# A change to a kernel

A Trainium2 kernel in raw Bass. Each change is traced through the code before it is run; then its result is given, and at the end why.

## The inputs

From the reference program:

~~~python
kernel_name = 'mk_gnn_preln_d1_gnn_r8_7d2c9c'
~~~

The reference program's inputs, by name, type and shape:

~~~text
x: float32 [6250, 128]
src: int32 [100000]
dst: int32 [100000]
edge_type_8: int32 [100000]
node_type_8: int32 [6250]
L0_gnn_Wk: float32 [2, 8, 128, 128]
L0_gnn_Wq: float32 [2, 8, 128, 128]
L0_gnn_Wv: float32 [2, 8, 128, 128]
L0_gnn_Wa: float32 [2, 8, 128, 128]
L0_gnn_pri: float32 [2, 8, 8]
L0_gnn_Watt: float32 [2, 8, 8, 16, 16]
L0_gnn_Wmsg: float32 [2, 8, 8, 16, 16]
L0_gnn_skip: float32 [2, 8]
L0_gnn_ln_g: float32 [2, 128]
L0_gnn_ln_b: float32 [2, 128]
L0_gnn_Wff: float32 [128, 128]
L0_gnn_bff: float32 [128]
~~~

## The kernel

This version passes the check below. Parts that the changes do not touch are left out, as marked.

~~~python
import concourse.bass as bass
from concourse import mybir
from contextlib import ExitStack
F32 = mybir.dt.float32
BF16 = mybir.dt.bfloat16
I32 = mybir.dt.int32
ALU = mybir.AluOpType
ACT = mybir.ActivationFunctionType
AX = mybir.AxisListType
P = 128
N = 6250
E = 100000
D = 128
H = 8
HS = D // H
TN = 8
R = 8
L = 2
# ... lines 19 to 22 left out
G = 14
GH = G * H
B = 56
# ... lines 26 to 32 left out
BIG = 1e30
# ... lines 34 to 44 left out
def constants(nc, sb, sem, weights):
# ... lines 46 to 54 left out
    c["row"] = sb("row_iota", [P, P])
    c["before"] = sb("before", [P, P])
    c["ones"] = sb("ones", [P, P])
    c["tile_mask"] = sb("tile_mask", [GH, G])
    c["head_of_row"] = sb("head_of_row", [GH, H])
    c["head_of_feature"] = sb("head_of_feature", [H, D])
# ... lines 61 to 63 left out
    with nc.sbuf_tensor("iota_i", [P, P], I32) as iota_i, nc.Block() as block:
        @block.gpsimd
        def _(pool):
            g = nc.gpsimd
            g.memset(c["ones"][:, :], 1.0).then_inc(made, 1)
# ... lines 69 to 71 left out
            one = c["ones"]
            g.affine_select(out=c["ident"][:, :], in_=one[:, :], compare_op=ALU.is_equal, fill=0.0, base=0,
# ... lines 74 to 76 left out
            g.affine_select(out=c["head_of_feature"][:, :], in_=one[0:H, :], compare_op=ALU.is_ge, fill=0.0,
                            base=0, pattern=[[1, D]], channel_multiplier=-HS).then_inc(made, 1)
            g.affine_select(out=c["tile_mask"][:, :], in_=one[0:GH, 0:G], compare_op=ALU.is_ge, fill=0.0,
                            base=0, pattern=[[-H, G]], channel_multiplier=1).then_inc(made, 1)
# ... lines 81 to 83 left out
            g.affine_select(out=c["tile_mask"][:, :], in_=c["tile_mask"][:, :], compare_op=ALU.is_ge,
                            fill=0.0, base=H - 1, pattern=[[H, G]], channel_multiplier=-1).then_inc(made, 1)
        @block.vector
        def _(dve):
            dve.wait_ge(made, 9)
            nc.vector.tensor_copy(c["number"][:, :], c["number_i"][:, :]).then_inc(copied, 1)
            nc.vector.tensor_copy(c["row"][:, :], iota_i[:, :]).then_inc(copied, 1)
            nc.vector.tensor_copy(c["type_iota"][:, :], iota_i[:, 0:TN]).then_inc(copied, 1)
            nc.vector.tensor_reduce(c["head_of_row"][:, :],
                                    c["ident"][0:GH, 0:GH].rearrange("p (g h) -> p h g", h=H),
# ... lines 94 to 101 left out
def edge_lists(nc, c, sem, x, ntype, dst, src, etype, edge_dst, edge_key, unsorted, tab, scratch, weights):
# ... lines 103 to 106 left out
    with ExitStack() as st:
        sb = lambda n, sh, d=F32: st.enter_context(nc.sbuf_tensor(n, sh, d))
        pb = lambda n, sh: st.enter_context(nc.psum_tensor(n, sh, F32))
# ... lines 110 to 115 left out
        ends_, size, tiles_, upto, shift_ = (sb(f"l_{n}", [P, TN]) for n in ("ends", "size", "tiles", "upto", "shift"))
# ... lines 117 to 126 left out
        with nc.Block() as block:
            @block.sync
            def _(sp):
# ... lines 130 to 146 left out
                sp.dma_start(scratch["q"][0:NP, :].rearrange("(p t) d -> p t d", t=NT), blank_q[:, :, :].to_broadcast([P, NT, D])).then_inc(s["stored"], 16)
                sp.wait_ge(s["stored"], 64)
            @block.vector
            def _(dve):
# ... lines 151 to 156 left out
                def per_kind(a):
                    return a[:, :].rearrange("p (k o) -> p k o", o=1).to_broadcast([P, TN, NT])
# ... lines 159 to 169 left out
                then(v.tensor_copy(tab["row_b"][:, :], c["row"][:, :]))
# ... lines 171 to 177 left out
                then(v.tensor_tensor(one_of[:, :, :], kind_of[:, :].rearrange("p (o t) -> p o t", o=1).to_broadcast([P, TN, NT]),
                                     per_kind(c["type_iota"]), ALU.is_equal))
# ... lines 180 to 190 left out
                then(v.tensor_tensor_scan(upto[:, :], tiles_[:, :], tiles_[:, :], 0.0, ALU.add, ALU.max))
                then(v.tensor_tensor(shift_[:, :], upto[:, :], tiles_[:, :], ALU.subtract))
# ... lines 193 to 199 left out
                then(v.tensor_scalar(astray[:, :], kind_of[:, :], float(TN), AWAY, ALU.is_equal, ALU.mult))
# ... lines 201 to 206 left out
                then(v.tensor_tensor(tab["at_place"][:, :, :], tab["row_b"][:, :].rearrange("p (o e) -> p o e", o=1).to_broadcast([P, NT, P]),
                                     place_lo[:, :].rearrange("p (t o) -> p t o", o=1).to_broadcast([P, NT, P]), ALU.is_equal))
                then(v.tensor_tensor(tab["in_tile"][:, :, :], tab["row_b"][:, 0:TT].rearrange("p (o e) -> p o e", o=1).to_broadcast([P, NT, TT]),
                                     place_hi[:, :].rearrange("p (t o) -> p t o", o=1).to_broadcast([P, NT, TT]), ALU.is_equal))
                then(v.tensor_scalar(hi_of[:, :], c["row"][:, 0:NT], float(NOWHERE), None, ALU.subtract))
                then(v.tensor_scalar(lo_of[:, :], hi_of[:, :], 0.0, c["number"][:, 0:1], ALU.mult, ALU.add))
                for n, a in enumerate((hi_of, lo_of)):
                    then(v.tensor_tensor(numbers[:, :, n, :], tab["in_tile"][:, :, :],
                                         a[:, :].rearrange("p (t o) -> p t o", o=1).to_broadcast([P, NT, TT]), ALU.mult))
# ... lines 216 to 219 left out
                then(v.tensor_copy(tile_n[:, :], c["row"][:, 0:TT]))
                then(v.tensor_tensor(reached[:, :, :], tile_n[:, :].rearrange("p (t o) -> p t o", o=1).to_broadcast([P, TT, TN]),
                                     upto[:, :].rearrange("p (o k) -> p o k", o=1).to_broadcast([P, TT, TN]), ALU.is_ge))
# ... lines 223 to 225 left out
                then(v.tensor_tensor(tab["type"][:, :, :], kind[:, :].rearrange("p (t o) -> p t o", o=1).to_broadcast([P, TT, TN]),
                                     c["type_iota"][:, :].rearrange("p (o k) -> p o k", o=1).to_broadcast([P, TT, TN]), ALU.is_equal))
# ... lines 228 to 234 left out
            def _(pe):
# ... lines 236 to 241 left out
                t.matmul(ps_all[:, 0:TN * NT], c["ones"][:, :], kinds, start=True, stop=True).then_inc(s["pe"], 1)
# ... lines 243 to 251 left out
            def _(act):
                act.wait_ge(s["filled"], 7 + 2 * L)
                with nc.allow_non_contiguous_dma(reason="small weights, once"):
                    for l in range(L):
                        for i, name in enumerate(("Watt", "Wmsg")):
                            for hd in range(H):
# ... lines 258 to 260 left out
                        for hd in range(H):
                            nc.scalar.dma_start(c["pri"][l][hd * HS:(hd + 1) * HS, :],
                                                weights["pri"][l, hd:hd + 1, :].to_broadcast([HS, R])).then_inc(c["relations_in"], 16)
                        nc.scalar.dma_start(c["skip"][l][:, :], weights["skip"][l:l + 1, :].to_broadcast([P, TN])).then_inc(c["relations_in"], 16)
# ... lines 265 to 270 left out
def edge_sort(nc, c, sem, edge_dst, edge_key, unsorted, slots):
    s = Signals(sem, "sort")
    C1, C2 = 10, 6
    with ExitStack() as st:
        sb = lambda n, sh, d=F32: st.enter_context(nc.sbuf_tensor(f"s_{n}", sh, d))
        dst, key = sb("dst", [P, T], I32), sb("key", [P, T], I32)
        dstf, number = sb("dstf", [P, T]), sb("number", [P, T])
        after, diag, same = sb("after", [P, P]), sb("diag", [P, P]), sb("same", [P, P])
        zero, count, run = sb("zero", [P, NT]), sb("count", [P, NT]), sb("run", [P, NT])
        col, rank, total, held, place = (sb(n, [P, 1]) for n in ("col", "rank", "total", "held", "place"))
# ... lines 281 to 289 left out
        with nc.Block() as block:
# ... lines 291 to 303 left out
            def _(dve):
                v = nc.vector
                def chain(at):
# ... lines 307 to 313 left out
                with where_unsorted(dve):
                    then = chain(0)
                    then(v.memset(zero[:, :], 0.0))
                    then(v.tensor_tensor(after[:, :], c["ones"][:, :], c["before"][:, :], ALU.subtract))
# ... lines 318 to 320 left out
                    with dve.Fori(0, T) as t:
                        dve.wait_ge(s["go"], t * 3 + 1)
                        then = chain(t * C1 + 4)
# ... lines 324 to 327 left out
                        then(v.tensor_scalar(same[:, :], ps[:, :], col[:, 0:1], None, ALU.is_equal))
                        then(v.reduce_sum(total[:, :], same[:, :], axis=AX.X))
                        then(v.tensor_tensor(same[:, :], same[:, :], after[:, :], ALU.mult))
                        then(v.reduce_sum(rank[:, :], same[:, :], axis=AX.X))
# ... lines 332 to 334 left out
                        then(v.tensor_tensor(total[:, :], total[:, :], held[:, :], ALU.add), wait=False)
                    then = chain(4 + T * C1)
# ... lines 337 to 341 left out
                    with dve.Fori(0, T) as t:
                        dve.wait_ge(s["go"], (t + T) * 3 + 2)
                        then = chain(t * C2 + (4 + T * C1 + 3))
# ... lines 345 to 353 left out
            def _(pe):
                with where_unsorted(pe):
                    with pe.Fori(0, T) as t:
                        pe.wait_ge(s["dv"], t * C1 + 7)
                        nc.tensor.matmul(ps[:, :], c["ones"][:, :], diag[:, :], start=True, stop=True).then_inc(s["pe"], 1)
                    pe.wait_ge(s["dv"], 4 + T * C1 + 1)
                    nc.tensor.matmul(ps1[:, :], c["before"][:, :], run[:, NT - 1:NT], start=True, stop=True).then_inc(s["pe"], 1)
            @block.gpsimd
            def _(pool):
# ... lines 363 to 366 left out
                with where_unsorted(pool):
                    pool.wait_ge(s["slots"], 16)
                    ready()
                    with pool.Fori(0, T) as t:
# ... lines 371 to 375 left out
                        g.indirect_dma_start(out=slots[:, :], out_offset=at(idx), in_=total[:, :], in_offset=None).then_inc(s["put"], 16)
# ... lines 377 to 394 left out
def edge_tables(nc, c, sem, x, edge_dst, edge_key, tab, scratch):
    s = Signals(sem, "tables")
    with ExitStack() as st:
        sb = lambda n, sh, d=F32: st.enter_context(nc.sbuf_tensor(n, sh, d))
# ... lines 399 to 427 left out
        with nc.Block() as block:
            @block.sync
            def _(sp):
# ... lines 431 to 447 left out
                for to, of in ((tab["new"], scratch["new"]), (tab["pass"], scratch["pas"])):
                    sp.dma_start(to[:, :], of.rearrange("(p w) -> p w", p=1).to_broadcast([H, T])).then_inc(s["rows_in"], 16)
                rank_d = scratch["rank16"][0:EP].rearrange("(b g o e) -> g o b e", g=G, e=P, o=1)
                for g in range(G):
                    sp.dma_start(tab["ranks"][g * H:(g + 1) * H, :, :], rank_d[g].to_broadcast([H, B, P])).then_inc(s["lrb_in"], 16)
# ... lines 453 to 460 left out
            def _(dve):
# ... lines 462 to 483 left out
                then(v.tensor_tensor(r3, c3, c3[:, :, 0:1].to_broadcast([Q, K7, P]), ALU.subtract))
                then(v.tensor_scalar(new_f[:, :], s3[:, :, 0], -BIG, None, ALU.mult))
                v.tensor_copy(rank_b[:, :], rank[:, :]).then_inc(s["rank16"], 1)
                did(v.scalar_tensor_tensor(out=pas_f[:, :], in0=r3[:, :, P - 1], scalar=-BIG, in1=new_f[:, :],
                                           op0=ALU.mult, op1=ALU.add))
                did(v.tensor_scalar(trash[:, :], c["row"][:, 0:TT], float(P), float(NP), ALU.mult, ALU.add))
                then(v.tensor_copy(row_of[:, :, :], c["row"][:, :].rearrange("p (r o) -> p r o", o=1).to_broadcast([P, P, G])))
# ... lines 491 to 496 left out
                def hots(b, u, i):
                    if i is not None:
                        dve.wait_ge(s["counted"], b - HOTS + 1)
                    v.tensor_tensor(hot_lo[u][:, :, :], row_of[:, :, :],
                                    lo_t[:, bass.ds(b * G, G)].rearrange("p (o g) -> p o g", o=1).to_broadcast([P, P, G]),
                                    ALU.is_equal).then_inc(s["hot"], 1)
                    v.tensor_tensor(hot_hi[u][:, :, :], row_of[:, 0:NT, :],
                                    hi_t[:, bass.ds(b * G, G)].rearrange("p (o g) -> p o g", o=1).to_broadcast([P, NT, G]),
                                    ALU.is_equal).then_inc(s["hot"], 1)
# ... lines 506 to 530 left out
                for k, a in enumerate((slot_hi, slot_lo)):
                    v.tensor_tensor(slots[:, :, k, :], tab["in_tile"][:, :, :],
                                    a[:, :].rearrange("p (t o) -> p t o", o=1).to_broadcast([P, NT, TT]), ALU.mult).then_inc(s["slots"], 1)
# ... lines 534 to 543 left out
            def _(act):
                act.wait_ge(s["pe"], 3)
                nc.scalar.activation(tiles_of(lo_t[:, :]), ps_t[1][:, 0:K7, 0:Q], ACT.Copy).then_inc(s["lows"], 1)
                act.wait_ge(s["rank_ps"], 1)
                nc.scalar.activation(tiles_of(tab["rank"][:, :]), ps_t[1][:, 0:K7, 0:Q], ACT.Copy).then_inc(s["rank_t"], 1)
            @block.tensor
            def _(pe):
# ... lines 551 to 564 left out
                def count(b, u):
                    pe.wait_ge(s["hot"], b * 2 + 2)
# ... lines 567 to 575 left out
                t.matmul(ps_s[:, 128:128 + NT], c["ones"][:, :], has[:, :], start=True, stop=True).then_inc(s["pe"], 1)
# ... lines 577 to 596 left out
def node_stage(nc, c, s, own, spent, l, tab, scratch, acc, weights, out):
    first, last = l == 0, l == L
# ... lines 599 to 605 left out
        before = l if signals is not ag_in else l - 1
        return 16 * (before * len(range(at % turns, TT, turns)) + times)
    with ExitStack() as st:
        sb = lambda n, sh, d=F32: st.enter_context(nc.sbuf_tensor(f"n{l}_{n}", sh, d))
        pb = lambda n, sh: st.enter_context(nc.psum_tensor(f"n{l}_{n}", sh, F32))
# ... lines 611 to 616 left out
        if first:
            off = sb("off", [P, TT])
        xr = tab["x"] if first else sb("xr", [P, TT, D]) if last else None
        if not first:
# ... lines 621 to 646 left out
        with nc.Block(no_gpsimd_drain=True) as block:
            @block.sync
            def _(sp):
# ... lines 650 to 652 left out
                if not first:
# ... lines 654 to 658 left out
                if last:
                    load(gain_in[:, :], weights["ln_g"][l - 2:l - 1, :].to_broadcast([P, D]), s["w_small"])
                    load(shift_in[:, :], weights["ln_b"][l - 2:l - 1, :].to_broadcast([P, D]), s["w_small"])
                    load(bff[:, :], weights["bff"].rearrange("(o d) -> o d", o=1).to_broadcast([P, D]), s["w_small"])
# ... lines 663 to 665 left out
            def _(dve):
                v = nc.vector
                regs = [[dve.alloc_register(f"dve_kind{l}_{u}{k}") for k in range(4)] for u in range(3)]
                if not first:
# ... lines 670 to 674 left out
                    v.tensor_tensor(by_type[:, :, :], tab["type"][:, :, :],
                                    gates[:, :].rearrange("p (o t) -> p o t", o=1).to_broadcast([P, TT, TN]), ALU.mult).then_inc(s["by_type"], 1)
# ... lines 677 to 681 left out
                if not last:
                    dve.wait_ge(c["relations_in"], 16 * 3 * (H + 1) * L)
                    v.tensor_scalar(pri[:, :], pri[:, :], float(HS) ** -0.5, None, ALU.mult).then_inc(s["pri"], 1)
                    dve.wait_ge(s["pri"], 1)
                    v.tensor_tensor(bd[0][:, :, :], bd[0][:, :, :],
                                    pri[:, :].rearrange("p (r o) -> p r o", o=1).to_broadcast([P, R, 2 * HS]),
# ... lines 688 to 693 left out
                def weights_of(i):
                    k = kind(i, first)
# ... lines 696 to 722 left out
                def statistics(i):
                    u = i % 2
                    if not first:
# ... lines 726 to 728 left out
                    v.bn_stats(stats[u][:, :], xr[:, i, 0:D] if first else h[:, i, :]).then_inc(s["stats"], 1)
# ... lines 730 to 736 left out
                def inverses(k):
# ... lines 738 to 740 left out
                    if first:
# ... lines 742 to 748 left out
                def flags(k):
                    part = slice(k * B // 4, (k + 1) * B // 4)
                    of, ranks = tab["seam"][:, part, :], tab["ranks"][:, part, :]
# ... lines 752 to 754 left out
                    v.tensor_scalar(of[:, :, 1:P], of[:, :, 1:P], -BIG, None, ALU.mult).then_inc(s["flag_ends"], 1)
# ... lines 756 to 774 left out
                def step(i):
                    if last and real(i):
                        result(i)
                    if real(i + 10) and not first:
# ... lines 779 to 783 left out
                    if real(i + 8) and not first:
# ... lines 785 to 790 left out
                    if first and i in FLAG_STEPS:
                        flags(FLAG_STEPS.index(i))
                    if real(i + 8) and not first:
# ... lines 794 to 796 left out
                    if real(i + 3) and not first:
# ... lines 798 to 806 left out
            def _(act):
                a = nc.scalar
                if not first:
                    for k in range(1, GROUPS, 2):
                        n = min(ABOUT, NT - k * ABOUT)
                        act.wait_ge(s["sums_t"], k + 1)
                        a.activation(agg[:, k * ABOUT:k * ABOUT + n, :].rearrange("p g d -> p (g d)"), wide[:, k % 4, 0:n * D], ACT.Copy).then_inc(s["agg_a"], 1)
                    a.activation(gates[:, :], skip[:, :], ACT.Sigmoid).then_inc(s["gates"], 1)
                def sums_turned(i):
# ... lines 816 to 818 left out
                    a.activation(ag_t[i % 2][:, :], ps_ag[:, 0:P], ACT.Copy).then_inc(s["ag_t"], 1)
# ... lines 820 to 828 left out
                def normed(i):
                    act.wait_ge(s["off"], i // 4 + 1)
                    a.activation(h[:, i, :], xr[:, i, 0:D], ACT.Relu, bias=off[:, i:i + 1], scale=rstd[:, i:i + 1]).then_inc(s["norm"], 1)
                def rows_turned(i):
# ... lines 833 to 835 left out
                    if first:
                        ins = a.activation(ht[i % 2][:, :], ps_turn[:, 0:P], ACT.Copy)
                    else:
                        ins = a.activation(ht[i % 2][:, :], ps_turn[:, 0:P], ACT.Identity, bias=shift[:, 0:1], scale=gain[:, 0:1])
                    ins.then_inc(s["ht"], 1)
                def rows_out(i, q):
# ... lines 842 to 845 left out
                    a.activation(kv[i % KV][:, :, :, q * 32:(q + 1) * 32].rearrange("p r a f -> p a r f"),
                                 wide[:, q, :].rearrange("p (a r f) -> p a r f", a=2, r=R), ACT.Copy).then_inc(s["kv_a"], 1)
                def projected(i):
# ... lines 849 to 851 left out
                    a.activation(kv_t[i % 2][:, :, :], pairs(ps_out), ACT.Copy).then_inc(s["kv_t"], 1)
                def queries_out(i):
# ... lines 854 to 856 left out
                    a.activation(q_sb[i % NQ][:, :], ps_out[:, 2 * P:3 * P], ACT.Copy).then_inc(s["q_sb"], 1)
                def step(i):
# ... lines 859 to 868 left out
                    if real(i + 3) and first:
                        normed(i + 3)
                    if real(i + 9) and not first:
                        silu(i + 9)
                    if real(i + 10) and not first:
# ... lines 874 to 876 left out
            def _(pe):
                t = nc.tensor
                if not first:
# ... lines 880 to 912 left out
                def relate(i):
                    pe.wait_ge(s["kv_t"], i + 1)
                    if i == 0:
                        pe.wait_ge(s["built"], 1)
                        if not first:
# ... lines 918 to 933 left out
                def step(i):
                    if real(i) and not last:
                        relate(i)
                    if real(i + 1) and not last:
                        project(i + 1)
                    if real(i + 9) and not first:
                        linear(i + 9)
                    if real(i + 2):
                        turn_rows(i + 2)
                    if real(i + 10) and not first:
                        turn_sums(i + 10)
                    if real(i + 1) and last:
                        finish(i + 1)
                over(step)
            @block.gpsimd
            def _(pool):
                g = nc.gpsimd
                at = lambda ap, i: bass.IndirectOffsetOnAxis(ap=ap[:, i:i + 1], axis=0)
                def gather(i):
                    if i == 0:
                        pool.wait_ge(s["agg_out"], 16 * GROUPS)
                    if i >= AG:
                        pool.wait_ge(s["ag_ps"], i - AG + 1)
                    g.indirect_dma_start(out=ag[i % AG][:, :], out_offset=None, in_=scratch["agg"][:, :], in_offset=at(tab["sum_row"], i)).then_inc(ag_in[i % AG], 16)
                def put_q(i):
                    pool.wait_ge(s["q_sb"], i + 1)
                    g.indirect_dma_start(out=scratch["q"][:, :], out_offset=at(tab["slot"], i), in_=q_sb[i % NQ][:, :], in_offset=None).then_inc(q_put[i % NQ], 16)
                def put_kv(i):
                    pool.wait_ge(s["kv_a"], 2 * i + 2)
                    pool.wait_ge(s["kv_v"], 2 * i + 2)
                    g.indirect_dma_start(out=scratch["kv"].rearrange("(n r) d -> n (r d)", r=R), out_offset=at(tab["id"], i),
                                         in_=kv[i % KV][:, :, :, :].rearrange("p r a d -> p (r a d)"), in_offset=None,
                                         bounds_check=N - 1, oob_is_err=False).then_inc(kv_put[i % KV], 16)
                def put_out(i):
                    pool.wait_ge(s["y"], i + 1)
                    g.indirect_dma_start(out=out[:, :], out_offset=at(tab["id"], i), in_=y[i % NQ][:, :], in_offset=None,
                                         bounds_check=N - 1, oob_is_err=False).then_inc(q_put[i % NQ], 16)
                if not first:
                    for i in range(AG - 1):
                        gather(i)
                def step(i):
                    if real(i + 9 + AG) and not first:
                        gather(i + 9 + AG)
                    if real(i):
                        if last:
                            put_out(i)
                        else:
                            put_kv(i)
                    if real(i + 1) and not last:
                        put_q(i + 1)
                over(step)
                for u in range(NQ):
                    pool.wait_ge(q_put[u], count(q_put, u, len(range(u, TT, NQ))))
                if not last:
                    for u in range(KV):
                        pool.wait_ge(kv_put[u], count(kv_put, u, len(range(u, TT, KV))))
FOUR = 4
BANKS = 3
EDGE_TILES = -(-E // P)
SIZES = (G,) * (B - 1) + (EDGE_TILES - (B - 1) * G,)
BATCHES = len(SIZES)
FIRST = tuple(sum(SIZES[:b]) for b in range(BATCHES + 1))
FOURS = tuple(tuple(range(g, min(g + FOUR, n)) for g in range(0, n, FOUR)) for n in SIZES)
GROUP = tuple(sum(len(fours) for fours in FOURS[:b]) for b in range(BATCHES + 1))
UNTIL = tuple(FIRST[b] + four[-1] + 1 for b in range(BATCHES) for four in FOURS[b])
def edge_stage(nc, c, s, rows_in, spent, l, tab, scratch, acc, weights):
    q_in = [s[f"q_in{u}"] for u in range(2)]
    ranks_in = [s[f"ranks_in{u}"] for u in range(2)]
    EARLY = 8
    with ExitStack() as st:
        sb = lambda n, sh, d=F32: st.enter_context(nc.sbuf_tensor(f"g{l}_{n}", sh, d))
        pb = lambda n, sh: st.enter_context(nc.psum_tensor(f"g{l}_{n}", sh, F32))
        rows = [sb(f"rows{j}", [P, G, 2 * D]) for j in range(U)]
        qw = [sb(f"qw{u}", [P, G, D]) for u in range(2)]
        rank_row = sb("rank_row", [P, G * P], BF16)
        hot_t = [sb(f"hot_t{u}", [P, G, P]) for u in range(2)]
        hot = [sb(f"hot{u}", [P, G, P]) for u in range(2)]
        score = sb("score", [P, G, H])
        top, shifted, exp_t, total, alpha = (sb(n, [GH, P]) for n in ("top", "shifted", "exp_t", "total", "alpha"))
        ends = sb("ends", [GH, 4, G])
        tops, sums_of = sb("tops", [H, T + 1]), sb("sums_of", [H, T + 1])
# ... lines 1015 to 1021 stand in the diff
        ps_q = [pb(f"ps_q{u}", [P, FOUR, D]) for u in range(BANKS)]
        ps_sum = [pb(f"ps_sum{u}", [P, FOUR, P]) for u in range(BANKS)]
        ps_a, ps_b = pb("ps_a", [P, 512]), pb("ps_b", [P, 512])
# ... lines 1025 to 1031 stand in the diff
                body(b)
        def in_flight(b):
            return tuple(b - n if 0 <= b - n < BATCHES else None for n in range(3))
        def loaded(b, late):
            return 16 * sum(max(n - EARLY, 0) if late else min(n, EARLY) for n in SIZES[b % U:b + 1:U])
        def windows(engine, regs, b, g):
            if g == 0:
                at, n = FIRST[b] // G * NB, SIZES[b]
                engine.reg_load(regs[0:n], tab["w0"][0:1, at:at + n])
            return engine.snap(regs[g], min_val=0, max_val=N)
        with nc.Block(no_gpsimd_drain=True) as block:
            @block.sync
            def _(sp):
                spent.clear(sp)
                regs = [sp.alloc_register(f"sp_window{l}_{k}") for k in range(G)]
                def ranks(b):
                    of = scratch["rank16"][FIRST[b] * P:FIRST[b + 1] * P].rearrange("(o w) -> o w", o=1)
                    sp.dma_start(rank_row[:, 0:SIZES[b] * P], of.to_broadcast([P, SIZES[b] * P])).then_inc(ranks_in[b % 2], 16)
                def batch(b):
                    if b >= 2:
                        sp.wait_ge(s["spread"], GROUP[b - 1])
                    for g in range(SIZES[b]):
                        w = windows(sp, regs, b, g)
                        sp.dma_start(qw[b % 2][:, g, :], scratch["q"][bass.ds(w, P), :]).then_inc(q_in[b % 2], 16)
                    if b + 1 < BATCHES:
                        sp.wait_ge(s["hot_t"], b + 1)
                        ranks(b + 1)
                ranks(0)
                load_linears(sp, c, weights, l + 1)
                over(batch, 0)
                sp.wait_ge(c["w_in"], 16 * (3 + 4 * min(l + 1, L - 1) + (l + 1) // L))
            @block.gpsimd
            def _(pool):
                g_ = nc.gpsimd
                def batch(b):
                    for g in range(SIZES[b]):
                        if g % FOUR == 0 and b >= U:
                            pool.wait_ge(s["sums"], GROUP[b - U] + g // FOUR + 1)
                        at = FIRST[b] + g
                        g_.indirect_dma_start(out=rows[b % U][:, g, :], out_offset=None, in_=scratch["kv"][:, :],
                                              in_offset=bass.IndirectOffsetOnAxis(ap=tab["key"][:, at:at + 1], axis=0)).then_inc(rows_in[2 * (b % U) + (g >= EARLY)], 16)
                over(batch, 0)
            @block.vector
            def _(dve):
                v = nc.vector
                def one_hot(b):
                    n = SIZES[b]
                    dve.wait_ge(ranks_in[b % 2], 16 * (b // 2 + 1))
                    if b >= 2:
                        dve.wait_ge(s["spread"], GROUP[b - 1])
                    v.tensor_tensor(hot_t[b % 2][:, 0:n, :].rearrange("p g e -> p (g e)"), rank_row[:, 0:n * P], number_ps.to_broadcast([P, n * P]),
                                    ALU.is_equal).then_inc(s["hot_t"], 1)
                def one_hot_by_edge(b):
                    at, n = FIRST[b], SIZES[b]
# ... lines 1086 to 1092 stand in the diff
                        dve.wait_ge(rows_in[2 * (b % U)], loaded(b, False))
                    if k * FOUR == EARLY:
                        dve.wait_ge(rows_in[2 * (b % U) + 1], loaded(b, True))
                    half = rows[b % U][:, four[0]:four[-1] + 1, 0:D]
                    dve.wait_ge(s["spread"], GROUP[b] + k + 1)
                    v.tensor_tensor(half, half, ps_q[(GROUP[b] + k) % BANKS][:, 0:len(four), :], ALU.mult).then_inc(s["prod"], 1)
                def scores(b):
                    n = SIZES[b]
                    dve.wait_ge(s["prod"], GROUP[b + 1])
                    v.reduce_sum(score[:, 0:n, :], rows[b % U][:, 0:n, 0:D].rearrange("p g (h d) -> p g h d", h=H),
                                 axis=AX.X).then_inc(s["score"], 1)
                def of_tiles(a, rows_):
                    return c["tile_mask"][0:rows_, :].rearrange("p (o g) -> p o g", o=1).to_broadcast([rows_, 2, G]), \
                        a[0:rows_, 0:P:P - 1].rearrange("p (a o) -> p a o", o=1).to_broadcast([rows_, 2, G])
# ... lines 1107 to 1116 stand in the diff
                    v.tensor_tensor(ends[0:m, 0:2, :], mask, two, ALU.mult).then_inc(s["ends"], 1)
# ... lines 1118 to 1126 stand in the diff
                    v.reciprocal(inverse[0:m, :], total[0:m, :]).then_inc(s["chain"], 1)
                    dve.wait_ge(s["chain"], b * CHAIN + 5)
                    v.tensor_tensor(alpha[0:m, :], exp_t[0:m, :], inverse[0:m, :], ALU.mult).then_inc(s["alpha"], 1)
                def joined_tops(b):
                    at, n = FIRST[b], SIZES[b]
                    dve.wait_ge(s["ends_ps"], b + 1)
                    v.tensor_tensor_scan(tops[:, at + 1:at + 1 + n], tab["pass"][:, at:at + n], last_top[:, 0:n],
                                         tops[:, at:at + 1], ALU.add, ALU.max).then_inc(s["chain"], 1)
                    dve.wait_ge(s["chain"], b * CHAIN + 6)
                    v.tensor_tensor(before[:, 0:n], tops[:, at:at + n], tab["new"][:, at:at + n], ALU.add).then_inc(s["chain"], 1)
                    dve.wait_ge(s["chain"], b * CHAIN + 7)
                    v.tensor_tensor(joint[:, 0:n], before[:, 0:n], first_top[:, 0:n], ALU.max).then_inc(s["chain"], 1)
                    dve.wait_ge(s["chain"], b * CHAIN + 8)
                    v.tensor_tensor(below[:, 1, 0:n], first_top[:, 0:n], joint[:, 0:n], ALU.subtract).then_inc(s["below"], 1)
                    v.tensor_tensor(below[:, 0, 0:n], before[:, 0:n], joint[:, 0:n], ALU.subtract).then_inc(s["below"], 1)
                def joined_sums(b):
                    at, n = FIRST[b], SIZES[b]
                    dve.wait_ge(s["grown"], b + 1)
                    v.scalar_tensor_tensor(out=coeff[:, 0:n], in0=tab["pass"][:, at:at + n], scalar=0.0, in1=grown[:, 0, 0:n], op0=ALU.is_equal, op1=ALU.mult).then_inc(s["chain"], 1)
                    v.scalar_tensor_tensor(out=add[:, 0:n], in0=tab["pass"][:, at:at + n], scalar=0.0, in1=grown[:, 1, 0:n], op0=ALU.is_lt, op1=ALU.max).then_inc(s["chain"], 1)
                    v.tensor_tensor(part[:, 1, 0:n], grown[:, 1, 0:n], first_sum[:, 0:n], ALU.mult).then_inc(s["chain"], 1)
                    dve.wait_ge(s["chain"], b * CHAIN + 10)
                    v.tensor_tensor(add[:, 0:n], add[:, 0:n], last_sum[:, 0:n], ALU.mult).then_inc(s["chain"], 1)
                    dve.wait_ge(s["chain"], b * CHAIN + 12)
                    v.tensor_tensor_scan(sums_of[:, at + 1:at + 1 + n], coeff[:, 0:n], add[:, 0:n], sums_of[:, at:at + 1],
                                         ALU.mult, ALU.add).then_inc(s["chain"], 1)
                    dve.wait_ge(s["chain"], b * CHAIN + 13)
                    v.tensor_tensor(part[:, 0, 0:n], grown[:, 0, 0:n], sums_of[:, at:at + n], ALU.mult).then_inc(s["chain"], 1)
                    dve.wait_ge(s["chain"], b * CHAIN + 14)
                    v.tensor_tensor(whole[:, 0:n], part[:, 0, 0:n], part[:, 1, 0:n], ALU.add).then_inc(s["chain"], 1)
                    dve.wait_ge(s["chain"], b * CHAIN + 15)
                    v.reciprocal(whole[:, 0:n], whole[:, 0:n]).then_inc(s["chain"], 1)
                    dve.wait_ge(s["chain"], b * CHAIN + 16)
                    v.tensor_tensor(share[:, :, 0:n], part[:, :, 0:n], whole[:, 0:n].rearrange("p (o g) -> p o g", o=1).to_broadcast([H, 2, n]),
                                    ALU.mult).then_inc(s["share"], 1)
                def gains(b, k):
                    four, q = FOURS[b][k], GROUP[b] + k
                    dve.wait_ge(s["scale_sb"], b + 1)
                    dve.wait_ge(s["sums"], q + 1)
                    if q >= BANKS:
                        dve.wait_ge(s["joined"], UNTIL[q - BANKS])
                    v.tensor_tensor(gained[q % BANKS][:, 0:len(four)], ps_sum[q % BANKS][:, 0:len(four), 0], scale[b % 2][:, 1, four[0]:four[-1] + 1],
                                    ALU.mult).then_inc(s["gained"], 1)
                def messages(b):
                    n = SIZES[b]
                    dve.wait_ge(s["alpha_ps"], b + 1)
                    half = rows[b % U][:, 0:n, D:2 * D].rearrange("p g (h d) -> p g h d", h=H)
                    v.tensor_tensor(half, half, alpha_ps[:, 0:n * H].rearrange("p (g h o) -> p g h o", h=H, o=1).to_broadcast([P, n, H, HS]),
                                    ALU.mult).then_inc(s["message"], 1)
                def step(b):
                    new, mid, old = in_flight(b)
                    has = lambda batch, k: batch is not None and k < len(FOURS[batch])
                    if has(new, 0):
                        products(new, 0)
                    if mid is not None:
                        one_hot_by_edge(mid)
                        own_maxima(mid)
                    if has(old, 0):
                        gains(old, 0)
                    if has(new, 1):
                        products(new, 1)
                    if b + 1 < BATCHES:
                        one_hot(b + 1)
                    if mid is not None:
                        own_shares(mid)
                    if has(old, 1):
                        gains(old, 1)
                    if mid is not None:
                        joined_tops(mid)
                        messages(mid)
                        joined_sums(mid)
                    if has(new, 2):
                        products(new, 2)
                    if has(new, 3):
                        products(new, 3)
                    if has(old, 2):
                        gains(old, 2)
                    if new is not None:
                        scores(new)
                    if has(old, 3):
                        gains(old, 3)
                v.memset(acc[:, :], 0.0).then_inc(s["zeroed"], 1)
# ... lines 1209 to 1215 stand in the diff
            def _(act):
                a = nc.scalar
                regs = [act.alloc_register(f"act_window{l}_{k}") for k in range(G)]
                def means(b, k):
                    q = GROUP[b] + k
                    for n, g in enumerate(FOURS[b][k]):
                        w, tile = windows(act, regs, b, g), FIRST[b] + g
# ... lines 1223 to 1229 stand in the diff
                        if tile > 0:
                            act.wait_ge(s["joined"], tile)
# ... lines 1232 to 1243 stand in the diff
                    if mid is not None:
                        act.wait_ge(s["shifted"], mid + 1)
                        a.activation(exp_t[0:SIZES[mid] * H, :], shifted[0:SIZES[mid] * H, :], ACT.Exp).then_inc(s["exp_t"], 1)
                    if has(old, 0):
                        means(old, 0)
                    if has(old, 1):
                        means(old, 1)
                    if mid is not None:
                        act.wait_ge(s["below"], 2 * mid + 2)
                        a.activation(grown[:, :, 0:SIZES[mid]], below[:, :, 0:SIZES[mid]], ACT.Exp).then_inc(s["grown"], 1)
                    if has(old, 2):
                        means(old, 2)
                    if mid is not None:
                        act.wait_ge(s["scale_ps"], mid + 1)
                        a.activation(scale[mid % 2][:, :, 0:SIZES[mid]], scale_ps[:, 0:2 * SIZES[mid]].rearrange("p (a g) -> p a g", a=2), ACT.Copy).then_inc(s["scale_sb"], 1)
                    if has(old, 3):
                        means(old, 3)
                    if new is not None:
                        flags(new)
                over(step, 2)
                act.wait_ge(s["joined"], EDGE_TILES)
            @block.tensor
            def _(pe):
                t = nc.tensor
                def sums(b, k):
                    q = GROUP[b] + k
                    if k == 0:
                        pe.wait_ge(s["message"], b + 1)
                        pe.wait_ge(s["hot"], b + 1)
                    if q >= BANKS:
                        pe.wait_ge(s["joined"], UNTIL[q - BANKS])
                    for n, g in enumerate(FOURS[b][k]):
                        ins = t.matmul(ps_sum[q % BANKS][:, n, :], rows[b % U][:, g, D:2 * D], hot[b % 2][:, g, :], start=True, stop=True)
                    ins.then_inc(s["sums"], 1)
                def spread(b, k):
                    q = GROUP[b] + k
                    if k == 0:
                        pe.wait_ge(q_in[b % 2], 16 * sum(SIZES[b % 2:b + 1:2]))
                        pe.wait_ge(s["hot_t"], b + 1)
                    if q >= BANKS:
                        pe.wait_ge(s["prod"], q - BANKS + 1)
                    for n, g in enumerate(FOURS[b][k]):
                        ins = t.matmul(ps_q[q % BANKS][:, n, :], hot_t[b % 2][:, g, :], qw[b % 2][:, g, :], start=True, stop=True)
                    ins.then_inc(s["spread"], 1)
                def step(b):
                    new, mid, old = in_flight(b)
                    has = lambda batch, k: batch is not None and k < len(FOURS[batch])
                    if has(new, 0):
                        spread(new, 0)
                    if mid is not None:
                        m = SIZES[mid] * H
                        pe.wait_ge(s["score"], mid + 1)
                        t.transpose(score_t[0:m, :], score[:, 0:SIZES[mid], :].rearrange("p g h -> p (g h)"), c["ident"][:, :]).then_inc(s["score_t"], 1)
                    if has(new, 1):
                        spread(new, 1)
                    if has(old, 0):
                        sums(old, 0)
                    if has(new, 2):
                        spread(new, 2)
                    if has(old, 1):
                        sums(old, 1)
                    if mid is not None:
                        pe.wait_ge(s["ends"], 2 * mid + 2)
                        pe.wait_ge(s["alpha"], mid + 1)
                        t.matmul(ends_ps, c["head_of_row"][0:m, :], ends[0:m, :, :].rearrange("p a g -> p (a g)"), start=True, stop=True).then_inc(s["ends_ps"], 1)
                        t.transpose(alpha_ps[:, 0:m], alpha[0:m, :], c["ident"][0:m, 0:m]).then_inc(s["alpha_ps"], 1)
                    if has(new, 3):
                        spread(new, 3)
                    if has(old, 2):
                        sums(old, 2)
                    if has(old, 3):
                        sums(old, 3)
                    if mid is not None:
                        pe.wait_ge(s["share"], mid + 1)
                        t.matmul(scale_ps[:, 0:2 * SIZES[mid]], c["head_of_feature"][:, :], share[:, :, 0:SIZES[mid]], start=True, stop=True).then_inc(s["scale_ps"], 1)
                over(step, 2)
CHAIN = 16
def gnn(nc: bass.Bass, x, src, dst, edge_type_8, node_type_8, Wk, Wq, Wv, Wa, pri, Watt, Wmsg, skip, ln_g, ln_b,
        Wff, bff, out):
    weights = dict(Wk=Wk, Wq=Wq, Wv=Wv, Wa=Wa, pri=pri, Watt=Watt, Wmsg=Wmsg, skip=skip, ln_g=ln_g, ln_b=ln_b,
# ... lines 1324 to 1329 left out
    with ExitStack() as st:
        sb = lambda n, s, d=F32: st.enter_context(nc.sbuf_tensor(n, s, d))
        sem = lambda n: st.enter_context(nc.semaphore(n))
        c = constants(nc, sb, sem, weights)
        tab = dict(key=sb("edge_key_sb", [P, T + U * G], I32), tile_type=sb("tile_type", [1, TT], I32),
                   seam=sb("seam_flags", [GH, B, P + 1], BF16),
                   w0=sb("window_starts_sb", [1, B * NB], I32), new=sb("tile_new_sb", [H, T], BF16),
                   id=sb("node_id", [P, TT], I32), slot=sb("node_slot", [P, TT], I32), sum_row=sb("node_sum_row", [P, TT], I32), type=sb("node_type", [P, TT, TN], BF16))
        tab["pass"] = sb("tile_pass_sb", [H, T], BF16)
# ... lines 1339 to 1343 left out
        tab["ranks"] = early.enter_context(nc.sbuf_tensor("tile_ranks", [GH, B, P], BF16))
# ... lines 1345 to 1379 left out
~~~

## The check

Each version is built for the chip and then run in the instruction-level simulator with its race detector on. The run must end, and the outputs must be finite and agree with the reference within bounds. A version can fail by a data race, a semaphore race, a deadlock, NaN or inf, wrong values, a read of memory that it has not written, or a refusal by the build. The simulator fills memory that was never written with NaN and refuses most reads of bytes that still belong to an earlier tile.

## Change 1, to the kernel above

~~~diff
--- before.py
+++ after.py
@@ -1015,7 +1015,6 @@
         before, joint, coeff, add = (sb(n, [H, G]) for n in ("before", "joint", "coeff", "add"))
         below, grown, part, share = (sb(n, [H, 2, G]) for n in ("below", "grown", "part", "share"))
         whole = sb("whole", [H, G])
-        seam = sb("seam", [GH, P + 1], BF16)
         same = sb("same", [GH, P + 1], BF16)
         scale = [sb(f"scale{u}", [P, 2, G]) for u in range(2)]
         gained = [sb(f"gained{u}", [P, FOUR]) for u in range(BANKS)]
@@ -1025,7 +1024,7 @@
         score_t, ends_ps = ps_a[0:GH, 0:P], ps_a[0:H, P:P + 4 * G]
         fwd, upto, number_ps = ps_a[0:GH, 2 * P:3 * P], ps_a[0:GH, 3 * P:4 * P], ps_a[:, 2 * P - 1:2 * P]
         inverse = fwd
-        alpha_ps, scale_ps = ps_b[:, 0:GH], ps_b[:, P:P + 2 * G]
+        alpha_ps, scale_ps, row_ps = ps_b[:, 0:GH], ps_b[:, P:P + 2 * G], ps_b[:, 2 * P:3 * P]
         first_top, last_top, first_sum, last_sum = (ends_ps[:, n * G:(n + 1) * G] for n in range(4))
         def over(body, more):
             for b in range(BATCHES + more):
@@ -1086,7 +1085,7 @@
                     if b >= 2:
                         dve.wait_ge(s["sums"], GROUP[b - 1])
                     v.tensor_tensor(hot[b % 2][:, 0:n, :], tab["rank"][:, at:at + n].rearrange("p (g o) -> p g o", o=1).to_broadcast([P, n, P]),
-                                    c["row"][:, :].rearrange("p (o r) -> p o r", o=1).to_broadcast([P, n, P]), ALU.is_equal).then_inc(s["hot"], 1)
+                                    row_ps.rearrange("p (o r) -> p o r", o=1).to_broadcast([P, n, P]), ALU.is_equal).then_inc(s["hot"], 1)
                 def products(b, k):
                     four = FOURS[b][k]
                     if k == 0:
@@ -1107,10 +1106,9 @@
                 def own_maxima(b):
                     m = SIZES[b] * H
                     dve.wait_ge(s["score_t"], b + 1)
-                    dve.wait_ge(s["flags"], 2 * b + 2)
-                    v.tensor_tensor_scan(fwd[0:m, :], seam[0:m, 0:P], score_t[0:m, :], -BIG, ALU.add, ALU.max).then_inc(s["chain"], 1)
+                    v.tensor_tensor_scan(fwd[0:m, :], tab["seam"][0:m, b, 0:P], score_t[0:m, :], -BIG, ALU.add, ALU.max).then_inc(s["chain"], 1)
                     dve.wait_ge(s["chain"], b * CHAIN + 1)
-                    v.tensor_tensor_scan(top[0:m, ::-1], seam[0:m, 1:P + 1][:, ::-1], fwd[0:m, ::-1], -BIG, ALU.add, ALU.max).then_inc(s["chain"], 1)
+                    v.tensor_tensor_scan(top[0:m, ::-1], tab["seam"][0:m, b, 1:P + 1][:, ::-1], fwd[0:m, ::-1], -BIG, ALU.add, ALU.max).then_inc(s["chain"], 1)
                     dve.wait_ge(s["chain"], b * CHAIN + 2)
                     v.tensor_tensor(shifted[0:m, :], score_t[0:m, :], top[0:m, :], ALU.subtract).then_inc(s["shifted"], 1)
                     mask, two = of_tiles(top, m)
@@ -1118,9 +1116,10 @@
                 def own_shares(b):
                     m = SIZES[b] * H
                     dve.wait_ge(s["exp_t"], b + 1)
+                    dve.wait_ge(s["flags"], b + 1)
                     v.tensor_tensor_scan(upto[0:m, :], same[0:m, 0:P], exp_t[0:m, :], 0.0, ALU.mult, ALU.add).then_inc(s["chain"], 1)
                     dve.wait_ge(s["chain"], b * CHAIN + 3)
-                    v.tensor_tensor_scan(total[0:m, ::-1], seam[0:m, 1:P + 1][:, ::-1], upto[0:m, ::-1], -BIG, ALU.add, ALU.max).then_inc(s["chain"], 1)
+                    v.tensor_tensor_scan(total[0:m, ::-1], tab["seam"][0:m, b, 1:P + 1][:, ::-1], upto[0:m, ::-1], -BIG, ALU.add, ALU.max).then_inc(s["chain"], 1)
                     dve.wait_ge(s["chain"], b * CHAIN + 4)
                     mask, two = of_tiles(total, m)
                     v.tensor_tensor(ends[0:m, 2:4, :], mask, two, ALU.mult).then_inc(s["ends"], 1)
@@ -1209,7 +1208,8 @@
                 v.memset(tops[:, 0:1], -BIG).then_inc(s["zeroed"], 1)
                 v.memset(sums_of[:, 0:1], 0.0).then_inc(s["zeroed"], 1)
                 v.tensor_copy(number_ps, c["number"][:, :]).then_inc(s["zeroed"], 1)
-                dve.wait_ge(s["zeroed"], 4)
+                v.tensor_copy(row_ps, c["row"][:, :]).then_inc(s["zeroed"], 1)
+                dve.wait_ge(s["zeroed"], 5)
                 one_hot(0)
                 over(step, 2)
             @block.scalar
@@ -1223,7 +1223,7 @@
                         if n == 0:
                             act.wait_ge(s["gained"], q + 1)
                         if tile == 0:
-                            act.wait_ge(s["zeroed"], 4)
+                            act.wait_ge(s["zeroed"], 5)
                         else:
                             act.wait_ge(s["copied"], tile)
                         a.activation(acc[:, bass.ds(w + 1, P - 1)], ps_sum[q % BANKS][:, n, 1:P], ACT.Copy).then_inc(s["copied"], 1)
@@ -1232,12 +1232,10 @@
                         at = acc[:, bass.ds(w, 1)]
                         a.activation(at, at, ACT.Identity, scale=scale[b % 2][:, 0, g:g + 1], bias=gained[q % BANKS][:, n:n + 1]).then_inc(s["joined"], 1)
                 def flags(b):
-                    m, first = SIZES[b] * H, FIRST[b] % G * H
+                    m = SIZES[b] * H
                     if b >= 1:
                         act.wait_ge(s["alpha"], b)
-                    of_batch = tab["seam"][first:first + m, FIRST[b] // G, :]
-                    a.activation(seam[0:m, :], of_batch, ACT.Copy).then_inc(s["flags"], 1)
-                    a.activation(same[0:m, :], of_batch, ACT.Relu, bias=c["ones"][first:first + m, 0:1]).then_inc(s["flags"], 1)
+                    a.activation(same[0:m, :], tab["seam"][0:m, b, :], ACT.Relu, bias=c["ones"][0:m, 0:1]).then_inc(s["flags"], 1)
                 def step(b):
                     new, mid, old = in_flight(b)
                     has = lambda batch, k: batch is not None and k < len(FOURS[batch])
~~~

### Trace

1. The diff, hunk by hunk.
- The SBUF tile `seam` [GH, P+1] BF16 is dropped.
- `row_ps = ps_b[:, 2 * P:3 * P]` is a new view, columns 256 to 383 of the bank that also holds `alpha_ps` (0 to 111) and `scale_ps` (128 to 155).
- `one_hot_by_edge` takes `row_ps` in place of `c["row"]`.
- `own_maxima` loses its wait on `flags`, and both scans read `tab["seam"][0:m, b, ...]`.
- `own_shares` gains `wait_ge(s["flags"], b + 1)`, and its second scan reads `tab["seam"]`.
- The prologue adds a copy into `row_ps`; `zeroed` goes from 4 to 5 on Vector and Scalar.
- Scalar `flags` keeps only the `same` activation, one increment per batch, with partitions 0:m.

2. Indices. EDGE_TILES = ceil(100000/128) = 782, so SIZES is fifty-five 14s and a last 12. FIRST[b] = 14b for b = 0..55, so the old `FIRST[b] % G * H` is 0 and `FIRST[b] // G` is b. The new slices name the same bytes: b=0, row 0; b=30, row 30; b=55, m = 96, row 55. `tab["seam"]` is [GH, B, P+1] with B = 56, so b = 55 is in bounds. The removed copy was BF16 to BF16, so the values do not change. The table is filled in the node stage's `flags(k)`, in an earlier block; only readers are visible here. These indices are right.

3. Does the `flags` count still fit? Increments are now one per batch, and `own_shares(b)` waits for b+1: 1, 31, 56 for b = 0, 30, 55. `same` has its only reader in `own_shares`. Overwriting it in `flags(b)` waits `s["alpha"] >= b`, and `alpha(b-1)` follows the scan that read `same`. No other printed wait uses `flags`.

4. Did the removed wait in `own_maxima` protect anything else? It made Vector wait for Scalar's step b.
- `shifted` rewritten: `exp_t(b-1)` was awaited in `own_shares(b-1)`.
- `below`: `grown` was awaited in `joined_sums(b-1)`.
- `gained`: `joined` is awaited in `gains`.
- `exp_t` rewritten by Scalar comes after `shifted`, issued behind the previous alpha on Vector.

No SBUF buffer depended on it. It stood after `one_hot_by_edge` in the step, so it would not have ordered the new read in any case.

5. `zeroed`: increments are acc, tops, sums_of, number_ps, row_ps, which makes five. Both waits say 5. `row_ps` is written by Vector before `one_hot(0)`, and the first reader is `one_hot_by_edge(0)` in step 1, after that wait. Initialised under the right name.

6. Operand rules. The `hot` compare has `tab["rank"]` in SBUF and `row_ps` in PSUM, so one PSUM tensor input. The scan into `fwd` has `tab["seam"]` in SBUF and `score_t` in PSUM; `top` has `fwd` in PSUM, and `total` has `upto` in PSUM. The copy writes 4-byte words. PE writes with start=True into ps_b clear written bits, not data, so the row numbers survive. Columns 256:384 overlap neither neighbour. Legal.

7. ps_b now has a Vector read early in every step that has a mid batch. The Trainium skill's PSUM page says two engines on one bank and quadrant at once collide, disjoint columns and read against read included, so order must hold per bank. Before the change, the accesses were:
- PE: alpha transpose, waiting `ends` and `alpha`.
- Vector: `messages`, waiting `alpha_ps`.
- PE: scale matmul, waiting `share`, which Vector issues after `messages`.
- Scalar: `scale_sb`, waiting `scale_ps`.
- Next alpha: needs `exp_t` of the next batch, issued by Scalar after `scale_sb`.

That is a closed chain. The question is where the new read fits.

8. Against the alpha transpose of the same batch: PE waits `alpha(mid)`, which Vector issues after `one_hot_by_edge(mid)`. Closed.

9. Against the PE scale matmul, middle step s=30. The matmul for batch 28 is last in PE step 29. Vector step 30 begins with `products(30, 0)`, which waits `spread >= GROUP[30] + 1`. PE reaches that spread after the scale matmul, and the tensor page says matmuls complete in program order. Then `one_hot_by_edge(29)` reads. Ordered.

10. The same in step 56. `in_flight(56)` gives new = None, mid = 55, old = 54. `products` is skipped. `one_hot_by_edge(55)` waits only `sums >= GROUP[54]`. PE step 55 ends with `sums(53, 2)`, `sums(53, 3)`, and then the scale matmul for batch 54. GROUP[54] counts batches 0 to 53, so its last increment is `sums(53, 3)`, directly before the matmul in question. Vector's last waits in step 55 are `spread` for group 2 of batch 55, `scale_sb >= 54`, its own `prod`, `sums` for group 3 of batch 53, and `joined` for group 0 of batch 53; none covers `scale_ps` number 55. The PE write of ps_b[:, 128:156] and the Vector read of ps_b[:, 256:384] are therefore unordered, on the same bank and all quadrants.

11. Against Scalar's read of `scale_ps`, step 30. Scalar step 29 runs `means(27, 2)`, then `scale_sb` for batch 28, then `means(27, 3)`. Vector, before `one_hot_by_edge(29)`, knows `scale_sb >= 28` (batches 0 to 27) from `gains(27, k)`, the `sums` count GROUP[28], and `spread` of batch 30. PE's `spread(30, 0)` waits `prod`, `hot_t` and `q_in`; `sums(27, 3)` waits `joined` only through `means(27, 0)`. None of these implies the activation on batch 28's `scale_ps`. Scalar's read and Vector's read of one bank are unordered in step 30 and in like steps. With s=1 there is no earlier scale, so the first instance is s=2.

12. Was such a pair present before? `number_ps` in ps_a is read by `one_hot(b + 1)` after `score_t` of mid and before the `ends` that release PE, and Scalar never reads ps_a. `ps_sum` goes through `gained` and `joined`. The printed chains keep these banks ordered, so step 11 is new.

13. Timing: Vector has a long `scores` between `share` and the next hot read, so actual overlap may be rare. That duration is not a semaphore edge. Values are likely right if no collision strikes. No deadlock is seen, and no wait exceeds its increments.

14. Weighing: indices, counts and operands hold. The weak place is `row_ps` in ps_b: unordered with Scalar's `scale_ps` read from step 2, and with PE's last-step matmul. The forecast is a PSUM bank conflict reported as a race. The remaining doubt is whether the detector judges by bank, and read against read.

Verdict before the run: it fails with a data race (chance of passing: 35 in 100).

### Result

The version failed with a data race.

~~~text
PsumBankConflict: PSUM bank conflict (core 0): DVE READ(g0_ps_b) and the earlier Activation READ(g0_ps_b) both use PSUM bank 7, partitions 0-31, and nothing orders them: the earlier instruction is Activation instruction #413 and engine DVE is only synchronized with Activation instructions through #412.
Prior Instruction I-17552 : ACT Activation wait:S[edges_scale_ps]>=1 out=[dt.float32@g0_scale0_set:[[28, 128], [1, 28]]] in=[dt.float32@g0_ps_b_set+128:[[512, 128], [1, 28]], 0, 1, 0] func=ActivationFunctionType.Copy  update:S[edges_scale_sb]++1
Current Instruction I-13324 : DVE TensorTensor out=[dt.float32@g0_hot1_set:[[1792, 128], [1, 1792]]] in=[dt.bfloat16@edge_rank_sb_set+14:[[784, 128], [1, 14], [0, 128]], dt.float32@g0_ps_b_set+256:[[512, 128], [0, 14], [1, 128]]] op=AluOpType.is_equal  update:S[edges_hot]++1
~~~

## Trying a fix

Step 11 found this: Activation #413, waiting `edges_scale_ps` >= 1, is `scale_sb` for batch 0; the DVE read into `g0_hot1` is `one_hot_by_edge(1)` in step 2. DVE is synchronized only through #412. A `scale_sb` wait before that read also orders step 10's matmul.

~~~diff
--- before.py
+++ after.py
@@ -1085,4 +1085,6 @@
                     if b >= 2:
                         dve.wait_ge(s["sums"], GROUP[b - 1])
+                    if b >= 1:
+                        dve.wait_ge(s["scale_sb"], b)
                     v.tensor_tensor(hot[b % 2][:, 0:n, :], tab["rank"][:, at:at + n].rearrange("p (g o) -> p g o", o=1).to_broadcast([P, n, P]),
                                     row_ps.rearrange("p (o r) -> p o r", o=1).to_broadcast([P, n, P]), ALU.is_equal).then_inc(s["hot"], 1)
~~~

A count of b means that batch b-1's scale matmul and Scalar read are finished; the next writer of `ps_b` waits for `alpha(b)`, behind the hot read. `gains(old, 0)` already waits for the same count later in the step, and Scalar reaches it using only Vector's previous step, so no deadlock is expected. The remaining risk is a fault hidden behind the first, such as the direct reads of `tab["seam"]`; passing is likely. Chance of passing: 90 in 100.

The patched version passed the check.

The run confirms that the wait removes the reported conflict and that neither a deadlock nor a hidden fault follows in the check; the patched version was not run on a chip. The patch cures the fault and keeps `row_ps`. The compare and `own_maxima` behind it now await Scalar's copy of the previous batch's scale. Before change 1, `own_maxima` already stood behind that copy through its `flags` wait; only the compare's wait is new against that kernel. Moving `one_hot_by_edge(mid)` behind `gains(old, 0)`, which awaits the same count, would by the printed waits serve too; that was not run.

## Why change 1 failed

The deciding rule is on the Trainium skill's PSUM page: order is owed per bank and 32-partition quadrant, two reads included. That page reports that a ScalarE read with a VectorE read was measured to raise `PSUM_COLLISION` and that colliding readers mostly get wrong data, so a chip would be harmed when the two overlap. Before the change the operand was `c["row"]` in SBUF, and Vector read that bank only in `messages`, between `alpha_ps` and `share`.

The trace in hindsight. Step 11 decided it, and its first instance, s=2, is the one reported. Steps 8 and 9 hold.

The result settles step 14's doubt: the detector judges by bank and counts a read against a read. Step 4 also holds: the removed `flags` wait stood after the compare.

Step 10 named a second pair, PE's scale matmul for batch 54 against `one_hot_by_edge(55)`. The message does not show it. The patched version lacks it: there the compare waits `scale_sb` >= 55, and that copy itself waited `scale_ps` >= 55.

Step 13's remark on timing was not tested.

To carry over. When an operand moves from SBUF into spare columns of a shared PSUM bank, check its new write and reads against every other engine's access to that bank and quadrant, reads and disjoint columns included. Do this in a middle step, in the first step where both exist and in the drain steps, where some of the usual waits are skipped.
